# A change to a kernel

A Trainium2 kernel in Tile. Each change is traced through the code before it is run; then its result is given, and at the end why.

## The inputs

The reference program's inputs, by name, type and shape:

~~~text
x: float32 [16, 384, 16, 16]
L0_conv_qk_w: float32 [768, 384]
L0_conv_alpha: float32 [1, 12, 1, 1]
L0_conv_beta: float32 [1, 12, 1, 1]
L0_conv_gamma: float32 [1, 12, 1, 1]
L1_conv_dw_w: float32 [384, 1, 7, 7]
L1_conv_dw_b: float32 [384]
L1_conv_ln_g: float32 [384]
L1_conv_ln_b: float32 [384]
L1_conv_w1: float32 [384, 1536]
L1_conv_b1: float32 [1536]
L1_conv_grn_g: float32 [1536]
L1_conv_grn_b: float32 [1536]
L1_conv_w2: float32 [1536, 384]
L1_conv_b2: float32 [384]
L2_conv_fusion_w: float32 [384, 768]
L2_conv_fusion_b: float32 [384]
L2_conv_ln_w: float32 [384]
L2_conv_ln_b: float32 [384]
L3_conv_bn1_w: float32 [384]
L3_conv_bn1_b: float32 [384]
L3_conv_bn1_m: float32 [384]
L3_conv_bn1_v: float32 [384]
L3_conv_cw1: float32 [384, 384]
L3_conv_cb1: float32 [384]
L3_conv_dw: float32 [384, 1, 3, 3]
L3_conv_db: float32 [384]
L3_conv_bn2_w: float32 [384]
L3_conv_bn2_b: float32 [384]
L3_conv_bn2_m: float32 [384]
L3_conv_bn2_v: float32 [384]
L3_conv_cw2: float32 [384, 384]
L3_conv_cb2: float32 [384]
L3_conv_qkv_w: float32 [1152, 384]
L3_conv_proj_w: float32 [384, 384]
L3_conv_proj_b: float32 [384]
L3_conv_ln_w: float32 [384]
L3_conv_ln_b: float32 [384]
L3_conv_mlp_w1: float32 [384, 1536]
L3_conv_mlp_b1: float32 [1536]
L3_conv_mlp_w2: float32 [1536, 384]
L3_conv_mlp_b2: float32 [384]
~~~

## The kernel

This version passes the check below. Parts that the changes do not touch are left out, as marked.

~~~python
from contextlib import ExitStack
import concourse.bass as bass
import concourse.tile as tile
from concourse import mybir
from concourse.bass import ts
from concourse.masks import make_identity
from concourse._compat import with_exitstack
F32 = mybir.dt.float32
AF = mybir.ActivationFunctionType
ALU = mybir.AluOpType
AX = mybir.AxisListType
PSUM = bass.MemoryType.PSUM
P = 128
C = 384
NC = C // P
NB = 2
NF = 8
HW = 16
S = HW * HW
N = NF * S
HD = 32
NPAIR = C // (2 * HD)
FF = 4 * C
NFC = FF // P
BLK = 512
NBLK = N // BLK
NIP = NBLK
NQC = N // P
SLOT = 5
LEAD = 20 * NQC + 6
FIRST = NQC + 10
TURNS = (
# ... lines 33 to 39 left out
AFTER = ('x4', 0, 2)
RANK = {
# ... lines 42 to 46 left out
SLACK = 0.196
JUNK = 2
ADDS = (16, 8, 16, 16, 4, 4, 4, 2, 2, 8, 16, 16, 4, 16, 2, 4, 16, 8, 4, 4, 4, 4, 4, 4)
XB, YB, SB = 12, 2, 22
TB = BLK // P
RB = 2 * HW
HD3 = 48
MOST = 1e18
NJ = 4
PJ = 2 * HD3
NZ = PJ + 2 * NJ
MK = PJ + NJ * 2 * NJ
_VECS = [
# ... lines 60 to 62 left out
    ("L3_bn1_w", 1), ("L3_bn1_b", 1), ("L3_bn1_m", 1), ("L3_bn1_v", 1), ("L3_cb1", 1),
    ("L3_dw", 9), ("L3_db", 1),
    ("L3_bn2_w", 1), ("L3_bn2_b", 1), ("L3_bn2_m", 1), ("L3_bn2_v", 1), ("L3_cb2", 1),
    ("L3_proj_b", 1), ("L3_ln_w", 1), ("L3_ln_b", 1), ("L3_mlp_b2", 1),
]
_WIDE = ["L1_b1", "L1_grn_g", "L1_grn_b", "L3_mlp_b1"]
_COL, _NCOL = {}, 0
# ... lines 70 to 76 left out
    def __init__(self, tc, engine):
        self.tc, self.engine, self.last = tc, engine, None
    def __getattr__(self, name):
        make = getattr(self.engine, name)
        def pinned(*args, **kw):
            self.last = self.tc.keep_in_program_order(make(*args, **kw))
            return self.last
        return pinned
LAG = {"PE": 0.2, "ACT": 0.14, "DVE": 0.12}
class Op:
    def __init__(self, engine, length, after=(), takes=(), gives=(), makes=None, lag=None, table=None):
        self.engine, self.length, self.after = engine, length, after
        self.lag = LAG.get(engine, 0.0) if lag is None else lag
        self.takes, self.gives, self.makes, self.table = takes, gives, makes, table
        self.ready = None
class Plan:
    def __init__(self, room):
        self.room = {tag: [0.0] * n for tag, n in room.items()}
        self.free_at = {e: 0.0 for e in ("PE", "ACT", "DVE", "SP")}
        self.made, self.table = {}, None
    def start(self, op):
        at = self.free_at.get(op.engine, 0.0)
        for a in op.after:
            a = a if isinstance(a, Op) else self.made.get(a)
            if a is None or a.ready is None:
                return None
            at = max(at, a.ready)
# ... lines 104 to 111 left out
    def run(self, op):
        at = self.start(op)
        assert at is not None
        for tag, n in op.takes:
            del self.room[tag][:n]
# ... lines 117 to 126 left out
    def level(self, later):
        at = max(self.free_at.values())
        self.free_at = {e: at + later.get(e, 0.0) for e in self.free_at}
    def mark(self, key):
        self.made[key] = Op(None, 0.0, lag=0.0)
        self.made[key].ready = 0.0
    def step(self, task):
        if task.head is None or self.start(task.head) is None:
            return False
        self.run(task.head)
        task.advance()
        return True
    def holds(self, task, tag):
        return task.head is not None and not any(t == tag for t, _ in task.head.takes)
    def all(self, tasks, slack):
        while True:
            starts = []
            for t in tasks:
                at = None if t.head is None else self.start(t.head)
                if at is not None:
                    starts.append((at, t.rank, t))
            if not starts:
                assert all(t.head is None for t in tasks), [t.name for t in tasks if t.head]
                return
            first = min(starts, key=lambda s: s[:2])[0] + slack
            self.step(min((s for s in starts if s[0] <= first), key=lambda s: (s[1], s[0]))[2])
# ... lines 153 to 168 left out
    def __init__(self, name, rank, ops):
        self.name, self.rank, self.ops, self.rest = name, rank, ops, 0
        self.head = next(ops, None)
    def advance(self):
        self.head = next(self.ops, None)
def channel_means(dve, pool, X, cols, b, act=None):
    parts = pool.tile([P, NC, NBLK], F32, tag="parts", name=f"parts_{b}")
    gm = pool.tile([P, NC], F32, tag="gm", name=f"gm_{b}")
    def part(n):
        dve.tensor_reduce(parts[:, :, n], X[b][n], AX.X, ALU.add)
    def chunk(n, c):
        junk = pool.tile([P, BLK], F32, tag="junk", name=f"mean_{b}_{n}_{c}", bufs=1)
        act.activation(
            junk, X[b][n][:, c, :], AF.Identity, accum_out=parts[:, c, n : n + 1]
        )
    def whole():
        dve.tensor_reduce(gm, parts, AX.X, ALU.add)
        dve.scalar_tensor_tensor(gm, gm, -1.0 / N, cols("gamma"), ALU.mult, ALU.mult)
    if act:
        return gm, [
# ... lines 189 to 191 left out
def attention_general(tc, X, L0, block, col, cols, ident, first_loads):
    nc = tc.nc
    with ExitStack() as actx:
        wqp = actx.enter_context(tc.tile_pool(name="wqp", bufs=1))
        wqk_sb = wqp.tile([P, NC, 2, NC, P], F32, name="wqk_sb")
        first_loads(wqk_sb)
        vp = actx.enter_context(tc.tile_pool(name="vp", bufs=NQC))
        qkp = actx.enter_context(tc.tile_pool(name="qkp", bufs=2))
        ep = actx.enter_context(tc.tile_pool(name="ep", bufs=2))
        np_ = actx.enter_context(tc.tile_pool(name="np", bufs=4))
        sp = actx.enter_context(tc.tile_pool(name="sp", bufs=2))
        ps1 = actx.enter_context(tc.tile_pool(name="ps1", bufs=2, space=PSUM))
        ps2 = actx.enter_context(tc.tile_pool(name="ps2", bufs=2, space=PSUM))
        psa = actx.enter_context(tc.tile_pool(name="psa", bufs=2, space=PSUM))
        def bank(name):
            return ps1.tile([P, BLK], F32, tag="bank", name=name)
        for b in range(NB):
            V = []
            for t in range(NQC):
# ... lines 211 to 215 left out
                v = vp.tile([P, NPAIR, 3, HD], F32, tag="v", name=f"v_{b}_{t}")
# ... lines 217 to 221 left out
                V.append(v)
            gm, steps = channel_means(nc.vector, sp, X, cols, b)
            for s in steps:
                s()
            L0[b] = [block(f"l0_{b}_{n}") for n in range(NBLK)]
            va, dn = {}, {}
            for pr in range(NPAIR):
                g, half = pr // 2, pr % 2
                q = qkp.tile([P, N], F32, tag="q", name=f"q_{b}_{pr}")
                k = qkp.tile([P, N], F32, tag="k", name=f"k_{b}_{pr}")
# ... lines 232 to 255 left out
                mx = sp.tile([P, 2 * NQC, NBLK], F32, tag="mx", name=f"mx_{b}_{pr}")
                for t in range(NQC):
                    for n in range(NBLK):
                        for j in range(2):
                            sc = bank(f"sc_{b}_{pr}_{t}_{n}_{j}")
                            rows = slice(64 * j, 64 * j + HD)
                            nc.tensor.matmul(
                                sc, q[rows, ts(t, P)], k[rows, ts(n, BLK)], start=True, stop=True
                            )
                            nc.vector.tensor_reduce(
                                mx[:, j * NQC + t, n : n + 1], sc, AX.X, ALU.max
                            )
                nm = sp.tile([P, 2 * NQC], F32, tag="nm", name=f"nm_{b}_{pr}")
# ... lines 269 to 271 left out
                nmT = sp.tile([2 * NQC, P], F32, tag="nmT", name=f"nmT_{b}_{pr}")
                nc.vector.tensor_copy(nmT, nmp[: 2 * NQC, :P])
                for j in range(2):
                    nc.sync.dma_start(
                        q[64 * j + HD : 64 * j + HD + 1, :].rearrange(
                            "o (t p) -> o t p", p=P
# ... lines 278 to 280 left out
                for n in range(NBLK):
                    av = psa.tile([P, BLK], F32, tag="av", name=f"av_{b}_{pr}_{n}")
                    for t in range(NQC):
                        st = ps2.tile([P, 2, BLK], F32, tag="st", name=f"st_{b}_{pr}_{n}_{t}")
# ... lines 285 to 293 left out
                        e = ep.tile([P, 2, BLK], F32, tag="e", name=f"e_{b}_{pr}_{n}_{t}")
# ... lines 295 to 303 left out
                    if half == 0:
                        va[n] = np_.tile([P, BLK], F32, tag="va", name=f"va_{b}_{g}_{n}")
                        dn[n] = np_.tile([P, BLK], F32, tag="dn", name=f"dn_{b}_{g}_{n}")
# ... lines 307 to 310 left out
                    if half == 1:
                        xg = np_.tile([P, BLK], F32, tag="xg", name=f"xg_{b}_{g}_{n}", bufs=1)
                        nc.scalar.activation(
# ... lines 314 to 316 left out
                            scale=col("alpha", g),
                            bias=gm[:, g : g + 1],
                        )
                        nc.vector.reciprocal(dn[n], dn[n])
                        nc.vector.tensor_tensor(va[n], va[n], dn[n], ALU.mult)
                        nc.vector.scalar_tensor_tensor(
                            L0[b][n][:, g, :], va[n], col("beta", g), xg, ALU.mult, ALU.add
                        )
def attention(tc, X, xt, L0, block, small, col, cols, ones, load_qk, banks, fill, bound):
# ... lines 326 to 328 left out
    with ExitStack() as actx:
        pool = lambda name, bufs, **kw: actx.enter_context(tc.tile_pool(name=name, bufs=bufs, **kw))
        wqk_sb = pool("wqp", 1).tile([P, NC, 2, NC, P], F32, name="wqk_sb")
        load_qk(wqk_sb)
        ep = pool("ep", 8)
        sp = pool("sp", 4)
# ... lines 335 to 337 left out
        def bank2(name):
            return pst.tile([P, 2, BLK], F32, tag="st", name=name)
        banks.append(lambda name: bank2(name)[:, 0, :])
        fill(-1)
        def projections(b, g):
            made = {w: [None] * NBLK for w in "qkv"}
            u = b * NC + g
            def qk(j, n, pp):
                w = "qk"[j]
                for c in range(NC):
                    pe.matmul(
                        pp,
                        wqk_sb[:, g, j, c, :],
                        X[b][n][:, c, :],
                        start=(c == 0),
                        stop=(c == NC - 1),
                    )
                o = made[w][n] = small(f"{w}_{u}_{n}")
                return lambda: act.copy(o, pp)
            def values(n):
                o = made["v"][n] = small(f"v_{u}_{n}")
                nc.sync.dma_start(o, xt[b, g, n])
            def key(n, pp):
                values(n)
                return qk(1, n, pp)
            step = lambda f, *a: lambda pp: f(*a, pp)
            early = [step(key, 0), step(qk, 0, 0)] + [step(key, n) for n in range(1, NBLK)]
            late = [step(qk, 0, n) for n in range(1, NBLK)]
            return made, early, late
        due = {}
        def unit(u, made, gm):
            b, g = units[u]
            q, keys, v = made["q"], made["k"], made["v"]
            adds = ADDS[u * NBLK : (u + 1) * NBLK]
            acc, sums = {}, {}
            def scores(n, t):
                es = []
                for i in range(2):
                    es.append(ep.tile([P, 2, BLK], F32, tag="e", name=f"e_{u}_{n}_{t}_{i}"))
                sts = [bank2(f"st_{u}_{n}_{t}_{i}") for i in range(2)]
                for h in range(4):
                    rows = slice(HD * h, HD * (h + 1))
                    pe.matmul(
                        sts[h // 2][:, h % 2, :],
                        keys[t // TB][rows, ts(t % TB, P)],
                        q[n][rows, :],
                        start=True,
                        stop=True,
                    )
                for i in range(2):
                    act.activation(es[i], sts[i], AF.Exp, scale=HD**-0.5)
                return es
            def weighted(n, t, es):
                if t == 0:
                    acc["av"] = pacc.tile([P, BLK], F32, tag="av", name=f"av_{u}_{n}")
                for h in range(4):
                    pe.matmul(
                        acc["av"][HD * h : HD * (h + 1), :],
                        v[t // TB][:, (t % TB) * P + HD * h : (t % TB) * P + HD * (h + 1)],
                        es[h // 2][:, h % 2, :],
                        start=(t == 0),
                        stop=(t == NQC - 1),
                    )
                at = t % adds[n]
                for i in range(2):
                    if at == 0:
                        sums[i] = es[i]
                    elif at == 1:
                        s = sp.tile([P, 2, BLK], F32, tag="s", name=f"s_{u}_{n}_{t}_{i}")
                        dve.tensor_tensor(s, sums[i], es[i], ALU.add)
                        sums[i] = s
                    else:
                        dve.tensor_tensor(sums[i], sums[i], es[i], ALU.add)
                k = (u * NBLK + n) * NQC + t
                if at == adds[n] - 1:
                    parts = 1 if t == NQC - 1 else 4
                    for i in range(parts):
                        due.setdefault(k + 2 + i * adds[n] // 4, []).append(
                            lambda i=i, summed=dict(sums): weights(
                                n, t, summed, ts(i, BLK // parts)
                            )
                        )
                for f in due.pop(k, ()):
                    f()
                if t == NQC - 1:
                    va = op.tile([P, BLK], F32, tag="va", name=f"va_{u}_{n}")
                    act.activation(va, acc["av"], AF.Copy, scale=1.0)
                    xg = op.tile([P, BLK], F32, tag="xg", name=f"xg_{u}_{n}")
                    act.activation(
                        xg, X[b][n][:, g, :], AF.Identity, scale=col("alpha", g), bias=gm
                    )
                    due[k + 2].append(lambda: finish(n, va, xg))
            def weights(n, t, summed, at):
                if t == adds[n] - 1 and at.start == 0:
                    acc["dn"] = pacc.tile([P, BLK], F32, tag="dn", name=f"dn_{u}_{n}")
                for h in range(4):
                    pe.matmul(
                        acc["dn"][HD * h : HD * (h + 1), at],
                        ones[:, :HD],
                        summed[h // 2][:, h % 2, at],
                        start=(t == adds[n] - 1 and at.start == 0),
                        stop=(t == NQC - 1),
                    )
            def finish(n, va, xg):
                if g == 0:
                    L0[b][n] = block(f"l0_{b}_{n}")
                k = u * NBLK + n
                r = op.tile([P, BLK], F32, tag="r", name=f"r_{u}_{n}")
                act.activation(r, acc["dn"], AF.Identity, accum_out=bound[:, 0, k : k + 1])
                def invert(i):
                    dve.reciprocal(r[:, ts(i, P)], r[:, ts(i, P)])
                def scale():
                    dve.tensor_tensor(va, va, r, ALU.mult)
                def check():
                    junk = op.tile([P, BLK], F32, tag="junk", name=f"junk_{u}_{n}", bufs=1)
                    act.activation(junk, r, AF.Identity, accum_out=bound[:, 1, k : k + 1])
                def put():
                    dve.scalar_tensor_tensor(
                        L0[b][n][:, g, :], va, col("beta", g), xg, ALU.mult, ALU.add
                    )
                todo = [*(lambda i=i: invert(i) for i in range(TB)), scale, put]
                for i, f in [*enumerate(todo), (8, check)]:
                    due.setdefault((k + 1) * NQC + 2 + i, []).append(f)
            return scores, weighted
        means = [channel_means(dve, op, X, cols, b, act if b else None) for b in range(NB)]
        for b, (_, steps) in enumerate(means):
            for i, s in enumerate(steps):
                due[b * NC * NBLK * NQC - 36 * b + (3 - b) * i] = [s]
        def project(name, steps):
            pp = bank2(name)
            for copy in [f(pp[:, i, :]) for i, f in enumerate(steps)]:
                copy()
            return 2.7 * len(steps)
        made, early, late_steps = projections(*units[0])
        for i in range(0, len(early), 2):
            project(f"p_{i}", early[i : i + 2])
        before = None
        for u, (b, g) in enumerate(units):
            steps = late_steps
            scores, weighted = unit(u, made, means[b][0][:, g : g + 1])
            if u + 1 < len(units):
                made, early, late_steps = projections(*units[u + 1])
                steps = steps + early
            for n in range(NBLK):
                for t in range(NQC):
                    es = scores(n, t)
                    added = 0.0
                    if before:
                        before()
                    before = lambda f=weighted, a=(n, t, es): f(*a)
                    if t == SLOT and steps:
                        added = project(f"p_{u}_{n}", steps[:2])
                        del steps[:2]
                    fill((u * NBLK + n) * NQC + t, added)
            assert not steps
        before()
        while due:
            for f in due.pop(min(due)):
                f()
        banks.pop()
@with_exitstack
def conv_seq_kernel(
    ctx: ExitStack,
    tc: tile.TileContext,
    x: bass.AP,
    xt: bass.AP,
    wqk: bass.AP,
    vecs: bass.AP,
    w1: bass.AP,
    w2: bass.AP,
    fusion_wT: bass.AP,
    cw1T: bass.AP,
    cw2T: bass.AP,
    qkv_wT: bass.AP,
    proj_wT: bass.AP,
    mlp_w1: bass.AP,
    mlp_w2: bass.AP,
    masks: bass.AP,
    out: bass.AP,
    unsafe,
):
    nc = tc.nc
    fast = unsafe is not None
    const = ctx.enter_context(tc.tile_pool(name="const", bufs=1))
    blocks = ctx.enter_context(tc.tile_pool(name="blocks", bufs=XB))
    def block(name, tag="x"):
        return blocks.tile([P, NC, BLK], F32, tag=tag, name=name, bufs=XB if tag == "x" else YB)
    X = {b: [block(f"x_{b}_{n}") for n in range(NBLK)] for b in range(NB)}
    vec = const.tile([P, _NCOL], F32, name="vec")
    mk = const.tile([P, MK + C], F32, name="mk")
    def load_x(b, n):
        nc.sync.dma_start(X[b][n], x[b, n])
    def load_qk(t, groups=range(NC)):
        for g in groups:
            nc.sync.dma_start(t[:, g], wqk[g])
    def first_loads(t):
        load_qk(t, [0])
        for n in range(NBLK):
            load_x(0, n)
        load_qk(t, range(1, NC))
        nc.sync.dma_start(mk, masks)
        for n in range(NBLK):
            load_x(1, n)
    nc.scalar.dma_start(vec, vecs)
    ident = const.tile([P, P], F32, name="ident")
    make_identity(nc, ident)
    ones = const.tile([P, P], F32, name="ones")
    nc.vector.memset(ones, 1.0)
    def col(name, c, k=0):
        at, n = _COL[name]
        return vec[:, at + c * n + k : at + c * n + k + 1]
    def cols(name, n=NC):
        at, _ = _COL[name]
        return vec[:, at : at + n]
    def constant(value, name):
        t = const.tile([P, 1], F32, name=name)
        nc.vector.memset(t, value)
        return t
    eps6, eps5 = constant(1e-6, "eps6"), constant(1e-5, "eps5")
    minus1, half1 = constant(-1.0, "minus1"), constant(0.5, "half1")
    bn = []
    for k, bias in (("L3_bn1_", None), ("L3_bn2_", "L3_db")):
        sc = const.tile([P, NC], F32, name=f"sc_{k}")
        sh = const.tile([P, NC], F32, name=f"sh_{k}")
        nc.scalar.activation(sc, cols(k + "v"), AF.Sqrt, bias=eps5)
        nc.vector.reciprocal(sc, sc)
        nc.vector.tensor_tensor(sc, sc, cols(k + "w"), ALU.mult)
        if bias is None:
            nc.vector.tensor_scalar(sh, cols(k + "m"), -1.0, None, ALU.mult)
        else:
            nc.vector.tensor_tensor(sh, cols(bias), cols(k + "m"), ALU.subtract)
        nc.vector.tensor_tensor(sh, sh, sc, ALU.mult)
        nc.vector.tensor_tensor(sh, sh, cols(k + "b"), ALU.add)
        bn.append((sc, sh))
    (sc1, sh1), (sc2, sh2) = bn
    dw3 = const.tile([P, NC, 9], F32, name="dw3")
    nc.vector.tensor_tensor(
        dw3,
        cols("L3_dw", 9 * NC).rearrange("p (c k) -> p c k", k=9),
        sc2.unsqueeze(2).to_broadcast([P, NC, 9]),
        ALU.mult,
    )
    fb = const.tile([P, NC], F32, name="fb")
    cb1 = const.tile([P, NC], F32, name="cb1")
    bound = const.tile([P, 2, NB * NC * NBLK], F32, name="bound")
    pe, act, dve = (InOrder(tc, e) for e in (nc.tensor, nc.scalar, nc.vector))
    banks = []
    pools = {}
    def open_pool(name, bufs, **kw):
        pools[name] = ctx.enter_context(tc.tile_pool(name=name, bufs=bufs, **kw))
    def small(name):
        return pools["s"].tile([P, BLK], F32, tag="s", name=name)
    def mm(name):
        return banks[-1](name)
    def load(pool, name, src, shape, pn=P):
        t = pools[pool].tile([P, *shape], F32, tag=pool, name=name)
        nc.sync.dma_start(t[:pn], src.rearrange("(k p) o -> p k o", p=pn))
        return t
    def vector(n, **kw):
        return Op("DVE", 0.07 + 0.00104 * n, **kw)
    def fused(n, **kw):
        return Op("DVE", 0.13 + 0.00104 * n, **kw)
    def scalar(n, columns=0, **kw):
        return Op("ACT", 0.04 + 0.00086 * n + 0.1 * columns, **kw)
    def tensor(n, **kw):
        return Op("PE", 0.00168 * n, **kw)
    plan = Plan({"s": SB, "mm": 8, "x": XB - 2 * NBLK, "y": YB, "wa": NC, "wb": NC})
    L0 = {b: [None] * NBLK for b in range(NB)}
    Y, W = {}, {}
    FG = FF // NC
    NG = FG // P
    def weights(pool, w, k, first):
        yield Op("SP", 2.5, takes=[(pool, 1)], makes=(pool, first, k), lag=0.0 if pool == "wa" and first + k == 0 else 3.0)
        W[pool, first, k] = (
            load(pool, f"{pool}_{first}_{k}", w[:, ts(k, FG)], (NC, FG))
            if pool == "wa"
            else load(pool, f"{pool}_{first}_{k}", w[ts(k, FG), :], (NG, C))
        )
    def middle_weights():
        W["fw"] = []
        for k in range(2):
            yield Op("SP", 2.0, makes=("fw", k), lag=3.0)
            W["fw"].append(load("wm", f"fw_{k}", fusion_wT[ts(k, C), :], (NC, C)))
        for name, src in (("ca", cw1T), ("cb", cw2T)):
            yield Op("SP", 2.0, makes=name, lag=3.0)
            W[name] = load("wm", name, src, (NC, C))
        W["qkv"] = []
        for k in range(3):
            yield Op("SP", 2.0, makes=("qkv", k), lag=3.0)
            W["qkv"].append(load("wm", f"qkv_{k}", qkv_wT[:, ts(k, C)], (NC, C)))
        yield Op("SP", 2.0, makes="pw", lag=3.0)
        W["pw"] = load("wp", "pw", proj_wT, (NC, C))
    def fusion_bias():
        yield tensor(NC, takes=[("mm", 1)])
        pm = mm("pm")
        pe.matmul(pm[:, :NC], ones, cols("L2_fusion_b"), start=True, stop=True)
        fm = pools["tiny"].tile([P, 1], F32, tag="fm1", name="fm1")
        yield vector(NC, gives=[("mm", 1)])
        dve.tensor_reduce(fm, pm[:, :NC], AX.X, ALU.add)
        yield vector(NC)
        dve.scalar_tensor_tensor(
            fb, fm.to_broadcast([P, NC]), -1.0 / C, cols("L2_fusion_b"), ALU.mult, ALU.add
        )
    def prepare():
        for k in range(2):
            fw = pools["tiny"].tile([P, NC], F32, tag="fm", name=f"fm_{k}")
            yield vector(NC * C, after=[("fw", k)])
            dve.tensor_reduce(fw, W["fw"][k], AX.X, ALU.add)
            yield vector(NC)
            dve.tensor_scalar(fw, fw, 1.0 / C, None, ALU.mult)
            yield vector(NC * C, makes=("fw ready", k))
            dve.tensor_tensor(
                W["fw"][k], W["fw"][k], fw.unsqueeze(2).to_broadcast([P, NC, C]), ALU.subtract
            )
        yield tensor(9 * 200, after=["ca"], takes=[("mm", 1)])
        pb = mm("pb1")
        for c in range(NC):
            for k in range(NC):
                pe.matmul(
                    pb[:, c : c + 1],
                    W["ca"][:, k, ts(c, P)],
                    sh1[:, k : k + 1],
                    start=(k == 0),
                    stop=(k == NC - 1),
                )
        yield vector(NC, gives=[("mm", 1)])
        dve.tensor_tensor(cb1, pb[:, :NC], cols("L3_cb1"), ALU.add)
        yield vector(NC * C, makes="ca ready")
        dve.tensor_tensor(
            W["ca"], W["ca"], sc1.unsqueeze(2).to_broadcast([P, NC, C]), ALU.mult
        )
    def safety():
        yield vector(2 * NB * NC * NBLK, after=[("hid", 0, 1, 0)])
        top = pools["tiny"].tile([P, 1], F32, tag="top", name="top")
        dve.tensor_reduce(top, bound, AX.XY, ALU.max)
        yield tensor(P, takes=[("mm", 1)])
        pt = mm("pt")
        pe.transpose(pt[:1, :P], top, ident)
        yield vector(P, gives=[("mm", 1)])
        flag = pools["tiny"].tile([1, 1], F32, tag="flag", name="flag")
        dve.tensor_reduce(flag, pt[:1, :P], AX.X, ALU.max)
        yield vector(1)
        dve.tensor_scalar(flag, flag, MOST, None, ALU.is_gt)
        yield vector(1)
        dve.tensor_copy(unsafe, flag)
    def depthwise(y, src, weight, bias, taps, last, **kw):
        r = taps // 2
        s3, y3 = (t.rearrange("p (h w) -> p h w", w=RB) for t in (src, y))
        prev = scalar(BLK, 2, **kw)
        yield prev
        act.activation(y, src, AF.Identity, scale=weight(r * taps + r), bias=bias)
        for dy in range(-r, r + 1):
            h0, h1 = max(0, -dy), HW - max(0, dy)
            for dx in range(-r, r + 1):
                if dy == 0 and dx == 0:
                    continue
                c0, c1 = max(0, -dx) * 2, (HW - max(0, dx)) * 2
                o = y3[:, h0:h1, c0:c1]
                end = dy == r and dx == r
                prev = fused((h1 - h0) * (c1 - c0), after=[prev], makes=last if end else None)
                yield prev
                dve.scalar_tensor_tensor(
                    o,
                    s3[:, h0 + dy : h1 + dy, c0 + 2 * dx : c1 + 2 * dx],
                    weight((dy + r) * taps + dx + r),
                    o,
                    ALU.mult,
                    ALU.add,
                )
    def together(*parts):
        parts = [[next(p), p] for p in parts]
        while parts:
            for p in list(parts):
                yield p[0]
                p[0] = next(p[1], None)
                if p[0] is None:
                    parts.remove(p)
    def convolutions():
        todo = [[(0, 0, 0)], [(0, 1, 0)], [(0, 0, 1)], [(0, 0, 2), (0, 1, 1)], [(0, 1, 2)]]
        todo += [[(b, i, c) for c in range(NC)] for b in range(NB) for i in range(NBLK)][YB:]
        for chunks in todo:
            for b, i, c in chunks:
                if c == 0:
                    tag = "y" if b == 0 or i < YB else "x"
                    after = [] if tag == "y" else [AFTER]
                    yield Op(None, 0.0, after=after, takes=[(tag, 1)], lag=0.0)
                    Y[b, i] = block(f"y_{b}_{i}", tag)
            yield from together(
                *(
                    depthwise(
                        Y[b, i][:, c, :],
                        L0[b][i][:, c, :],
                        lambda k, c=c: col("L1_dw_w", c, k),
                        col("L1_dw_b", c),
                        7,
                        ("y", b, i, c),
                        after=[("l0", b, i, c)],
                    )
                    for b, i, c in chunks
                )
            )
    def paired(t):
        return t.rearrange("p (s f) -> p s f", f=2)
    def wide(t):
        return t.unsqueeze(1).to_broadcast([P, NC, BLK])
    def centred(d, src, name, after):
        a = vector(BLK, after=after, takes=[("s", 3)])
        yield a
        s = [small(f"s{k}_{name}") for k in range(NC)]
        dve.tensor_tensor(s[0], src[:, 0, :], src[:, 1, :], ALU.add)
        a = vector(BLK, after=[a])
        yield a
        dve.tensor_tensor(s[0], s[0], src[:, 2, :], ALU.add)
        m = tensor(BLK, after=[a], takes=[("mm", 1)])
        yield m
        su = mm(f"su_{name}")
        pe.matmul(su, ones, s[0], start=True, stop=True)
        a = fused(NC * BLK, after=[m], gives=[("mm", 1)])
        yield a
        dve.scalar_tensor_tensor(d, wide(su), -1.0 / C, src, ALU.mult, ALU.add)
        return s, a
    def scaled(d, eps, name, after, s=None):
# ... lines 760 to 767 left out
        for c in range(1, NC):
            a = vector(BLK, after=[a, sq[c]])
            yield a
            dve.tensor_tensor(s[0], s[0], s[c], ALU.add)
        m = tensor(BLK, after=[a], takes=[("mm", 1)])
        yield m
# ... lines 774 to 776 left out
        yield a
        act.activation(s[1], sv, AF.Sqrt, scale=1.0 / C, bias=eps)
        a = Op("DVE", 3.27, after=[a])
        yield a
        dve.reciprocal(s[1], s[1])
        a = vector(NC * BLK, after=[a], gives=[("s", 3)])
        yield a
        dve.tensor_tensor(d, d, wide(s[1]), ALU.mult)
        return a
    def affine(d, w, b, after):
        made = []
        for c in range(NC):
            made.append(scalar(BLK, 2, after=[after]))
            yield made[c]
            act.activation(
                d[:, c, :], d[:, c, :], AF.Identity, scale=col(w, c), bias=col(b, c)
            )
        return made
    def hidden(d, first, bias, name, after, turn, done, last, extra=None):
        hid, made = [], []
        for f in range(NFC):
# ... lines 798 to 817 left out
            yield g
            act.activation(h, ph, AF.Gelu, bias=cols(bias, NFC)[:, f : f + 1])
            hid.append(h)
            made.append(g)
# ... lines 822 to 824 left out
    def second(hid, first, name, ready, last, before=None):
        po = []
        for f in range(NFC):
            k = f // NG
            after = [ready[f]] if before is None else [(yield from before(f))]
            m = tensor(
                NC * BLK,
# ... lines 832 to 847 left out
    def layer1(b, i):
        n = f"l1_{b}_{i}"
        at, before, last = turns[b, i, 0]
# ... lines 851 to 854 left out
        gx = pools["tiny"].tile([P, 2, NFC], F32, tag="gx", name=f"gx_{n}")
        squares = []
        def norms(f, h):
            for k in range(2):
                sq = Op("ACT", 0.43 + 0.13 * (k == 0))
                yield sq
                junk = pools["tiny"].tile([P, S], F32, tag="junk", name=f"junk_{n}_{f}_{k}", bufs=JUNK)
                act.activation(
                    junk, paired(h)[:, :, k], AF.Square, accum_out=gx[:, k, f : f + 1]
                )
            squares.append(sq)
        hid, _ = yield from hidden(
            y, at, "L1_b1", n, ds, before, ("hid", b, i, 0), last, norms
        )
        a = scalar(2 * NFC, after=squares[-1:], table="sqrt")
        yield a
        act.activation(gx, gx, AF.Sqrt)
        a = vector(2 * NFC, after=[a], gives=[("y" if b == 0 or i < YB else "x", 1)])
        yield a
        gs = pools["tiny"].tile([P, 2], F32, tag="gs", name=f"gs_{n}")
        dve.tensor_reduce(gs, gx, AX.X, ALU.add)
        m = tensor(120, after=[a], takes=[("mm", 1)])
        yield m
# ... lines 878 to 881 left out
        gm = pools["tiny"].tile([P, 2], F32, tag="gmean", name=f"gmean_{n}")
        dve.tensor_scalar(gm, pg[:, :2], 1.0 / FF, 1e-6, ALU.mult, ALU.add)
        dve.reciprocal(gm, gm)
        for k in range(2):
            dve.scalar_tensor_tensor(
                gx[:, k, :],
                gx[:, k, :],
                gm[:, k : k + 1],
                cols("L1_grn_g", NFC),
                ALU.mult,
                ALU.mult,
            )
        dve.tensor_scalar(gx, gx, 1.0, None, ALU.add)
        def normed(f):
            a = Op("ACT", 2 * 0.51, after=[ready])
            yield a
            for k in range(2):
                h = paired(hid[f])[:, :, k]
                act.activation(
# ... lines 901 to 903 left out
                    scale=gx[:, k, f : f + 1],
                    bias=cols("L1_grn_b", NFC)[:, f : f + 1],
                )
            return a
        po, m = yield from second(hid, at, n, None, last, normed)
        for c in range(NC):
# ... lines 910 to 912 left out
            xv = L0[b][i][:, c, :]
            dve.scalar_tensor_tensor(xv, po[c], col("L1_b2", c), xv, ALU.add, ALU.add)
    def centred_later(n, b, i):
        a = Op(None, 0.0, after=[("y", b, i, c) for c in range(NC)], lag=0.0)
        yield a
        return (yield from centred(Y[b, i], Y[b, i], n, [a]))
    def sobel(xv, t, ex, ey, after):
# ... lines 920 to 923 left out
        yield made[-1]
        dve.tensor_tensor(tr[:, :, 2 : RB - 2], xs[:, :, 4:], xs[:, :, : RB - 4], ALU.subtract)
        yield vector(2 * NC * HW, after=after)
        dve.tensor_copy(tr[:, :, :2], xs[:, :, 2:4])
        made.append(vector(2 * NC * HW, after=after))
        yield made[-1]
        dve.tensor_scalar(tr[:, :, RB - 2 :], xs[:, :, RB - 4 : RB - 2], -1.0, None, ALU.mult)
        yield vector(NC * RB, after=made)
        dve.tensor_scalar(ex[:, :, :RB], t[:, :, :RB], 2.0, None, ALU.mult)
        a = fused(n, after=made)
        yield a
        dve.scalar_tensor_tensor(
            ex[:, :, RB:], t[:, :, RB:], 2.0, t[:, :, : BLK - RB], ALU.mult, ALU.add
        )
        x = vector(n, after=[a])
        yield x
        dve.tensor_tensor(ex[:, :, : BLK - RB], ex[:, :, : BLK - RB], t[:, :, RB:], ALU.add)
        yield vector(2 * NC * HW, after=[a])
        dve.tensor_scalar(tr[:, :, :2], xs[:, :, :2], 2.0, None, ALU.mult)
        a = fused(n, after=[x])
        yield a
        dve.scalar_tensor_tensor(
            tr[:, :, 2:], xs[:, :, 2:], 2.0, xs[:, :, : RB - 2], ALU.mult, ALU.add
        )
        a = vector(n, after=[a])
        yield a
        dve.tensor_tensor(tr[:, :, : RB - 2], tr[:, :, : RB - 2], xs[:, :, 2:], ALU.add)
        y = [vector(n, after=[a])]
        yield y[-1]
        dve.tensor_tensor(
            ey[:, :, RB : BLK - RB], t[:, :, 2 * RB :], t[:, :, : BLK - 2 * RB], ALU.subtract
        )
        y.append(vector(NC * RB, after=[a]))
# ... lines 957 to 960 left out
        dve.tensor_scalar(
            ey[:, :, BLK - RB :], t[:, :, BLK - 2 * RB : BLK - RB], -1.0, None, ALU.mult
        )
        return [x], y
    def layer2(b, i):
# ... lines 966 to 972 left out
        for c in range(NC):
# ... lines 974 to 991 left out
            yield made[c]
            act.activation(t[:, c, :], pf, AF.Identity, bias=fb[:, c : c + 1])
        a = yield from scaled(t, eps5, n, made)
        for c in range(NC):
            g = scalar(BLK, 2, after=[a], table="gelu")
            yield g
            act.activation(
                t[:, c, :], t[:, c, :], AF.Gelu, scale=col("L2_ln_w", c), bias=col("L2_ln_b", c)
            )
        yield vector(NC * BLK, after=[g], gives=[("x", 3)], makes=("x2", b, i))
        dve.tensor_tensor(xv, xv, t, ALU.add)
    def layer3a(b, i):
        n = f"l3a_{b}_{i}"
# ... lines 1005 to 1008 left out
        for c in range(NC):
# ... lines 1010 to 1021 left out
            yield made[c]
            act.activation(h[:, c, :], pc, AF.Identity, bias=cb1[:, c : c + 1])
        yield from together(
            *(
                depthwise(
                    g[:, c, :],
                    h[:, c, :],
                    lambda k, c=c: dw3[:, c, k : k + 1],
                    sh2[:, c : c + 1],
                    3,
# ... lines 1032 to 1037 left out
        for c in range(NC):
# ... lines 1039 to 1053 left out
            xv = L0[b][i][:, c, :]
            dve.scalar_tensor_tensor(xv, pd, col("L3_cb2", c), xv, ALU.add, ALU.add)
    def phi(o, t, s, pn, m):
        s = s[:pn, : t.shape[-1]]
        a = scalar(t.shape[-1], 1, after=[m], gives=[("mm", 1)])
        yield a
        act.activation(s, t, AF.Square, bias=minus1[:pn])
        a = scalar(t.shape[-1], 1, after=[a], table="exp")
        yield a
        act.activation(o, s, AF.Exp, scale=-0.5, bias=half1[:pn])
        return a
    def layer3b(b, i):
# ... lines 1066 to 1072 left out
        for k in range(2):
# ... lines 1074 to 1122 left out
            dve.tensor_tensor(
                kv[:PJ, :, :PJ],
                pkv[:PJ, :, :PJ],
                mk[:PJ, :PJ].unsqueeze(1).to_broadcast([PJ, NJ, PJ]),
                ALU.mult,
            )
            dve.tensor_tensor(
                kv[:PJ, :, PJ:NZ],
                pkv[:PJ, :, PJ:NZ],
                mk[:PJ, PJ:MK].rearrange("p (j e) -> p j e", j=NJ),
                ALU.mult,
            )
            kvs.append(kv)
        qp, queries = [], []
        for c in range(NC):
# ... lines 1138 to 1150 left out
            qp.append(small(f"qp_{n}_{c}"))
            act.activation(qp[c], pq, AF.Square, bias=minus1)
            if c == 0:
                rest = small(f"qp_{n}_{NC}")
            for o, rows in ((qp[c], slice(PJ)), (rest[ts(c, HD)], slice(PJ, P))):
                e = scalar(BLK, 1, after=[a], table="exp")
                yield e
                act.activation(
                    o[rows] if rows.start is None else o,
                    qp[c][rows],
                    AF.Exp,
                    scale=-0.5,
                    bias=half1[rows],
                )
                queries.append(e)
# ... lines 1166 to 1182 left out
        z = small(f"z_{n}")
        act.activation(z[:PJ], pz[:PJ], AF.Identity, bias=eps6[:PJ])
        a = Op("DVE", 3.27, after=[a])
        yield a
        dve.reciprocal(z[:PJ], z[:PJ])
        m = tensor(600, after=[a], takes=[("mm", NC)])
        yield m
# ... lines 1190 to 1196 left out
        for c in range(NC):
# ... lines 1198 to 1215 left out
            yield a
            dve.tensor_tensor(qp[c], pn, zs, ALU.mult)
            ao.append(a)
        for c in range(NC):
# ... lines 1220 to 1231 left out
            xc = xv[:, c, :]
            dve.scalar_tensor_tensor(xc, pp, col("L3_proj_b", c), xc, ALU.add, ALU.add)
    def layer3c(b, i):
        n = f"l3c_{b}_{i}"
# ... lines 1236 to 1238 left out
        s, a = yield from centred(d, L0[b][i], n, [a])
        a = yield from scaled(d, eps5, n, [a], s)
        ds = yield from affine(d, "L3_ln_w", "L3_ln_b", a)
        at, before, last = turns[b, i, 1]
# ... lines 1243 to 1246 left out
        for c in range(NC):
# ... lines 1248 to 1255 left out
            dve.scalar_tensor_tensor(
                o, po[c], col("L3_mlp_b2", c), L0[b][i][:, c, :], ALU.add, ALU.add
            )
            yield Op("SP", 0.1, after=[a], gives=[("s", 1)], lag=2.5)
            nc.sync.dma_start(out[b, i, ts(c, P), :], o)
    turns, before = {}, None
    for at, (k, group) in enumerate(TURNS):
        for b, i in group:
            turns[b, i, k] = (at, before, (b, i) == group[-1])
            before = ("hid", b, i, k)
    bias = Task("bias", 0, fusion_bias())
    conv = Task("conv", RANK["conv"], convolutions())
    def rank(kind, b, i):
        return RANK[kind][b][i]
    def chain(*parts):
        for p in parts:
            yield from p
# ... lines 1273 to 1279 left out
    if fast:
# ... lines 1281 to 1283 left out
        def fill(t, added=0.0):
            nonlocal lag
            if t < 0:
                while plan.step(bias):
                    pass
                return
# ... lines 1290 to 1294 left out
            for task in (*leads, conv):
                if task.rest > t or t < (FIRST if task is conv else LEAD):
                    continue
                before = None
                while task is not conv or ("y", 0, YB - 1, NC - 1) not in plan.made:
                    op = task.head
                    if before and before.engine != op.engine:
# ... lines 1302 to 1309 left out
                    if op.engine in ("ACT", "PE"):
                        before = op
                        if task.head.engine == "ACT" and task is not conv:
                            task.rest = t + 1
                            break
# ... lines 1315 to 1317 left out
        attention(
            tc, X, xt, L0, block, small, col, cols, ones, first_loads, banks, fill, bound
        )
    else:
        attention_general(tc, X, L0, block, col, cols, ident, first_loads)
        open_pool("s", SB)
        open_pool("tiny", 2)
# ... lines 1325 to 1329 left out
    banks[:] = [lambda name: pools["mm"].tile([P, BLK], F32, tag="mm", name=name)]
    if not fast:
        while plan.step(bias):
            pass
    plan.level({"DVE": 8.0, "ACT": 5.0})
# ... lines 1335 to 1339 left out
    def mlp_weights(pool, which):
        return Task(
            f"{pool}_{which[0]}",
            0,
            chain(
                *(
                    weights(pool, mlps[TURNS[s][0]][pool == "wb"], k, s)
                    for s in which
                    for k in range(NC)
                )
            ),
        )
# ... lines 1352 to 1357 left out
_OUT = ((NB, NIP, C, BLK), "float32")
def _layout(i):
    import numpy as np
    def rows(v):
        return np.ascontiguousarray(v)
# ... lines 1363 to 1368 left out
    w = np.asarray(i["L0_conv_qk_w"]).reshape(2, NC, P, NC, P)
    a["wqk"] = rows(w.transpose(1, 4, 0, 3, 2))
    def perch(name):
        v = np.asarray(i[name])
        if name in ("L0_conv_alpha", "L0_conv_beta", "L0_conv_gamma"):
            v = np.repeat(v.reshape(-1), HD)
        v = v.reshape(-1, P, v.size // (NFC * P if v.size == FF else C))
        return v.transpose(1, 0, 2).reshape(P, -1)
    full = {n: "L0_conv_" + n for n in ("alpha", "beta", "gamma")}
    names = [n for n, _ in _VECS] + _WIDE
    a["vecs"] = rows(
        np.concatenate(
            [perch(full.get(n) or n.replace("_", "_conv_", 1)) for n in names], axis=1
# ... lines 1382 to 1404 left out
def kernel(**inputs):
# ... lines 1406 to 1410 left out
    for name, a in _layout(inputs).items():
        arrays[f"in_{name}_dram"] = a
        args.append(
            nc.dram_tensor(
# ... lines 1415 to 1418 left out
    args.append(
        nc.dram_tensor(
# ... lines 1421 to 1423 left out
    with tile.TileContext(nc) as tc:
        with tc.tile_pool(name="choice", bufs=1) as pool:
            unsafe = pool.tile([1, 1], mybir.dt.int32, name="unsafe")
# ... lines 1427 to 1435 left out
~~~

## The check

Each version is built for the chip and then run in the instruction-level simulator with its race detector on. The run must end, and the outputs must be finite and agree with the reference within bounds. A version can fail by a data race, a semaphore race, a deadlock, NaN or inf, wrong values, a read of memory that it has not written, or a refusal by the build. The simulator fills memory that was never written with NaN and refuses most reads of bytes that still belong to an earlier tile. Tile gives a tile its slot at its first write; tiles of one tag take their slots in the order in which the code first writes them, while other ready work may be reordered; a deadlock over slots is found when the kernel is built. The race detector takes semaphore waits and drains, with what follows from them, as order. Queue order serves between TensorE's matmuls and transposes, except in the row-tile case below; on another engine it does not order a compute instruction's write after an earlier compute instruction's read, whatever the distance. It also counts as data races, when nothing orders them, two engines on one PSUM bank and 32-partition quadrant, reads included; two matmuls from different row tiles of one tiling mode into one bank and quadrant; and two Pool instructions in which different Q7 cores both read or both write the same 16 partitions, the cores being counted from each operand's start partition. A wait on an engine's compute instruction covers its earlier compute instructions. Most reads of SBUF or PSUM bytes last written under another tensor's name are refused, padding included.

## Change 1, to the kernel above

~~~diff
--- before.py
+++ after.py
@@ -531,14 +531,17 @@
         for g in groups:
             nc.sync.dma_start(t[:, g], wqk[g])
     def first_loads(t):
-        load_qk(t, [0])
-        for n in range(NBLK):
+        nc.sync.dma_start(t[:, 0, 1], wqk[0][:, 1])
+        for c in range(NC):
+            nc.sync.dma_start(X[0][0][:, c, :], x[0, 0][:, c, :])
+        nc.sync.dma_start(t[:, 0, 0], wqk[0][:, 0])
+        nc.sync.dma_start(vec, vecs)
+        for n in range(1, NBLK):
             load_x(0, n)
         load_qk(t, range(1, NC))
         nc.sync.dma_start(mk, masks)
         for n in range(NBLK):
             load_x(1, n)
-    nc.scalar.dma_start(vec, vecs)
     ident = const.tile([P, P], F32, name="ident")
     make_identity(nc, ident)
     ones = const.tile([P, P], F32, name="ones")
~~~

### Trace

1. Diff in order.
 - `load_qk(t, [0])` becomes two DMAs, `t[:, 0, 1]` first and `t[:, 0, 0]` later. Buffer: `wqk_sb`, group 0.
 - `load_x(0, 0)` becomes three DMAs into `X[0][0][:, c, :]`, c = 0, 1, 2. The loop over the other blocks starts at n = 1.
 - `nc.sync.dma_start(vec, vecs)` appears inside `first_loads`, after the `t[:, 0, 0]` load.
 - `nc.scalar.dma_start(vec, vecs)` in the body of `conv_seq_kernel` is removed. No pool, tag, PSUM bank or hand-written semaphore changes.

2. Weight halves: are shapes and coverage right? `_layout` reshapes to (2, 3, 128, 3, 128) and transposes by (1, 4, 0, 3, 2), giving [3, 128, 2, 3, 128]. So `wqk[0][:, 1]` is [128, 3, 128]. `wqk_sb` is [128, 3, 2, 3, 128], so `t[:, 0, 1]` is [128, 3, 128] too. Halves 1 and 0 together fill group 0; `load_qk(t, range(1, NC))` fills groups 1 and 2. The first projection, `step(key, 0)`, is `qk(1, 0, pp)` and reads `wqk_sb[:, 0, 1, c, :]`, the half loaded first; `qk(0, 0, pp)` reads the other. Both are written earlier in the code than their readers, so the dependency is recorded.

3. X block 0: does every chunk arrive? c = 0 writes columns 0..511 of the 1536 per partition, c = 1 writes 512..1023, c = 2 writes 1024..1535. `block` makes [128, 3, 512], and `x[0, 0]` matched it whole before. Blocks 1..3 come from `range(1, NBLK)`, and NBLK = 2048/512 = 4. Nothing is missed. The first matmul reads `X[0][0][:, 0, :]`, which the first of the three DMAs writes.

4. `vec`: who writes it before its first reader? `first_loads` is only a definition at its place in the body. It is called by `load_qk(wqk_sb)` in `attention`, where it arrives as an argument, or by `first_loads(wqk_sb)` in `attention_general`. Both calls stand after `if fast:`, far below the constants.

5. Following the body after the definitions: `ident`, `ones`, `eps6`, `eps5`, `minus1` and `half1` are made without `vec`. Then comes the `bn` loop, first trip k = "L3_bn1_": `nc.scalar.activation(sc, cols(k + "v"), AF.Sqrt, bias=eps5)`. `cols` returns `vec[:, at : at + n]`, that is `vec[:, at : at + 3]`. No instruction issued so far writes `vec`. The same trip reads `cols(k + "w")`, `cols(k + "m")` and `cols(k + "b")`; the second trip also reads `cols(bias)`; `dw3` then reads `cols("L3_dw", 9 * NC)`, 27 columns. All these are direct calls, not deferred closures or generator steps.

6. Could the scheduler put the DMA in front of these readers? Tile's dependencies follow the order in which the code issues accesses. With the write issued later, the relation is write-after-read: the DMA must wait for the readers. Reordering cannot turn it into a producer. The later write on the sync queue therefore keeps the reads ahead of it on any legal schedule.

7. Is there another writer under the name `vec`? `const.tile([P, _NCOL], F32, name="vec")` is one tile in a bufs=1 pool, made anew in each call of `conv_seq_kernel`. The removed scalar-queue DMA was its only printed writer ahead of the `bn` loop. A tile gets its slot at its first write, so these readers address a tile that has neither contents nor a write behind it. With the removed DMA goes the wait that the ScalarE and VectorE constants had on it.

8. Later readers: `fill(-1)` runs the bias task after `load_qk(wqk_sb)`, so `cols("L2_fusion_b")` there follows the DMA. `col("alpha", g)` and `cols("gamma")` do as well. Only the `bn` and `dw3` constants are ahead of it. Had the read gone through, `sc1`, `sh1`, `sc2`, `sh2` and `dw3` would have carried NaN into layer 3, but that is a later consequence.

9. Weighing: the split loads in steps 2 and 3 hold. The moved `vec` load is a certain fault on every schedule: the first `Sqrt` activation reads `vec` before anything has written it. There is no unordered pair, since the write waits for the reads, and no cycle follows from a write waiting on earlier readers. The forecast is a refused read of never-written memory, met before NaN can reach an output.

Verdict before the run: it reads memory that it has not written, or goes out of bounds (chance of passing: 3 in 100).

### Result

The version read memory that it had not written, or went out of bounds.

~~~text
RuntimeError: Attempt to read data for sbuf tensor vec_73 (id: 15) accessed memory that's uninitialized
~~~

## Trying a fix

Step 5 found this fault: `vec_73` (id 15) is the tile `vec`, read uninitialized by the `bn` constants. The repair must issue the load ahead of them; `first_loads` is called too late, so the early scalar-queue load returns and the split loads stay.

~~~diff
--- before.py
+++ after.py
@@ -536,5 +536,4 @@
             nc.sync.dma_start(X[0][0][:, c, :], x[0, 0][:, c, :])
         nc.sync.dma_start(t[:, 0, 0], wqk[0][:, 0])
-        nc.sync.dma_start(vec, vecs)
         for n in range(1, NBLK):
             load_x(0, n)
@@ -543,4 +542,5 @@
         for n in range(NBLK):
             load_x(1, n)
+    nc.scalar.dma_start(vec, vecs)
     ident = const.tile([P, P], F32, name="ident")
     make_identity(nc, ident)
~~~

With the load issued before `ident`, every printed reader of `vec` follows its write and waits for it, as in the passing version. What remains of the change is two weight halves and three chunks of `X[0][0]`, which cover the same bytes. The build accepted those slices, and no tile or pool grows. The remaining risk is a fault in the split loads that the early stop hid, which steps 2 and 3 make unlikely. Chance of passing: 96 in 100.

The patched version passed the check.

The run confirms that an early load of `vec` ends the refused read and that the split weight and block loads pass beside it; the patched version was not run on a chip. The patch cures the fault with no order beyond what the readers need. It gives up one part of the change: `vec` is again loaded from the scalar queue, at its old place.

## Why change 1 failed

A version can fail by a read of bytes that no earlier instruction has written, as the check states, and dependencies follow the order of issue. Before the change, the load issued in the body wrote `vec` ahead of the `bn` loop and `dw3`, which read it; the change moved it into `first_loads`, which is called after them. On a chip `sc1`, `sh1`, `sc2`, `sh2` and `dw3` would be built from leftover SBUF bytes, by the code's order; not run.

The trace in hindsight. The forecast was right. Step 5 decided it, resting on step 4's observation that `first_loads` is only defined at that place; step 6 ruled out a rescue by the scheduler. Step 3's "The first matmul" is true in `attention` only of the projections: `fill(-1)` issues the bias matmul before them, and that one reads `ones` and `vec`. The forecast did not rest on it. The counts hold on recounting: [128, 3, 128] for each weight half, 3 chunks of 512 in 1536, NBLK = 4, and 27 columns for `dw3`. The patched version keeps the split weight and block loads, which supports steps 2 and 3 in the simulator. The NaN that step 8 put into layer 3 was not reached.

To carry over. When a load moves from straight-line code into a helper, find where the helper is called and check each reader of the loaded tile that the code issues before that call.
